# A change to a kernel

A Trainium2 kernel in raw Bass for eight cores. Each change is traced through the code before it is run; then its result is given, and at the end why.

## The inputs

From the reference program:

~~~python
kernel_name = 'mk_seq_preln_d1_jaxref_2048_92a719'
~~~

The reference program's inputs, by name, type and shape, before any split over the cores:

~~~text
L0_attn_x: float32 [8, 2048, 2048]
L0_attn_Wq: float32 [2048, 2048]
L0_attn_Wk: float32 [2048, 512]
L0_attn_Wv: float32 [2048, 512]
L0_attn_Wproj: float32 [2048, 2048]
L0_attn_q_gain: float32 [16]
L0_attn_q_A: float32 [2048, 16]
L0_attn_q_B: float32 [16, 2048]
L0_attn_k_A: float32 [2048, 16]
L0_attn_k_B: float32 [16, 512]
L0_attn_v_A: float32 [2048, 16]
L0_attn_v_B: float32 [16, 512]
L0_attn_p_A: float32 [2048, 16]
L0_attn_p_B: float32 [16, 2048]
L0_ffn_W_up: float32 [8192, 2048]
L0_ffn_W_gate: float32 [8192, 2048]
L0_ffn_W_down: float32 [2048, 8192]
~~~

## The kernel

This version passes the check below. Parts that the changes do not touch are left out, as marked.

~~~python
import numpy as np
from contextlib import ExitStack
import concourse.bass as bass
import concourse.mybir as mybir
from concourse.bass_utils import run_bass_kernel_spmd
F32 = mybir.dt.float32
BF16 = mybir.dt.bfloat16
I32 = mybir.dt.int32
AF = mybir.ActivationFunctionType
ALU = mybir.AluOpType
AX = mybir.AxisListType
B, T, D = 8, 2048, 2048
H, HKV, HD = 16, 4, 128
KV = HKV * HD
RANK = 16
DE = 8192
NT = T // 128
ND = D // 128
EPS_LN = 1e-5
EPS_RMS = float(np.finfo(np.float32).eps)
GAIN_MAX = 5.0
ENGS = ("sync", "gpsimd", "tensor", "vector", "scalar")
MAIN = {"tensor": "pe", "vector": "dv", "scalar": "ac", "gpsimd": "po"}
class Ctx:
    def __init__(self, handles):
        self.ops = {e: [] for e in ENGS}
        self.cnt = {}
        self.h = handles
        self.met = {}
    def new_sem(self, make, *names):
        for name in names:
            if name not in self.h:
                self.h[name] = make(name)
            self.cnt[name] = 0
    def wait(self, eng, *tokens):
        for tok in tokens:
            if tok is None:
                continue
            sem, tgt = tok
            assert 0 < tgt <= self.cnt[sem]
            if self.met.get((eng, sem), 0) >= tgt:
                continue
            self.met[eng, sem] = tgt
            h = self.h[sem]
            self.ops[eng].append(lambda e, h=h, tgt=tgt: e.wait_ge(h, tgt))
    def op(self, eng, fn, sem=None, inc=True):
        if not inc:
            self.ops[eng].append(fn)
            return None
        sem = sem or MAIN[eng]
        h = self.h[sem]
        self.cnt[sem] += 1
        self.ops[eng].append(lambda e, fn=fn, h=h: fn(e).then_inc(h, 1))
        return sem, self.cnt[sem]
    def dma(self, eng, sem, out, in_):
        h = self.h[sem]
        self.cnt[sem] += 16
        self.ops[eng].append(
            lambda e, o=out, i=in_, h=h: e.dma_start(
                out=o() if callable(o) else o, in_=i).then_inc(h, 16))
        return sem, self.cnt[sem]
    def now(self, sem):
        return (sem, self.cnt[sem]) if self.cnt[sem] else None
    def barrier(self):
        for eng in ENGS:
            self.wait(eng, *[self.now(s) for s in self.cnt if s not in ("gp", "gd")])
def make_consts():
    inv_freq = (1.0 / (np.float32(10000.0) **
                       (np.arange(0, 64, 2, dtype=np.float32) / np.float32(64.0))))
    freqs = np.arange(T, dtype=np.float32)[:, None] * inv_freq[None, :]
    def tiles(a):
        return np.ascontiguousarray(
            a.astype(np.float32).reshape(NT, 128, 32).transpose(1, 0, 2).reshape(128, 512))
    ident = np.eye(128, dtype=np.float32)
    r = np.arange(128)
    neg = np.where(r[None, :] <= r[:, None], 0.0, -1e30).astype(np.float32)
    return dict(cos=tiles(np.cos(freqs)), sin=tiles(np.sin(freqs)), ident=ident,
                neg=neg, negt=np.ascontiguousarray(neg.T), ones=np.ones((128, 128), np.float32))
def build_program():
    nc = bass.Bass("TRN2", target_bir_lowering=False)
    C = make_consts()
    def inp(name, shape):
        return nc.dram_tensor(name, shape, F32, kind="ExternalInput").ap()
# ... lines 84 to 97 left out
    outT = nc.dram_tensor("outT", [D, T], F32, kind="ExternalOutput").ap()
    y_dram = nc.dram_tensor("y_scr", [4, 128, 16, 512], BF16, kind="Internal").ap()
    acc_d = nc.dram_tensor("acc_scr", [D, T], F32, kind="Internal").ap()
# ... lines 101 to 103 left out
    neg_d = nc.inline_tensor(C["neg"], "negc").ap()
    negt_d = nc.inline_tensor(C["negt"], "negtc").ap()
    ones_d = nc.inline_tensor(C["ones"], "onesc").ap()
    made, sems = {}, {}
    with ExitStack() as outer:
        def tensor(stack, make, name, shape, dt):
            if name not in made:
                made[name] = stack.enter_context(make(name, shape, dt))
            return made[name]
        def emit(general):
            ctx = Ctx(sems)
            ctx.new_sem(lambda n: outer.enter_context(nc.semaphore(n)),
                    "pe", "dv", "ac", "po", "gp", "gd", "cst", "cs2",
                        "wc0", "wc1", "wc2", "wc3", "wc4", "wc5", "wc6", "wc7",
                        "wc8", "wc9", "wc10", "wc11", "wc12", "bm0", "bm1",
                        "xs0", "xs1", "pw0", "pw1", "pw2", "gns", "ys0", "ys1",
                        "wp0", "wp1", "wp2", "wp3", "pab", "ld0", "ld1", "ld2",
                        "yl0", "yl1", "xl0", "xl1", "xl2", "xl3", "xl4",
                        "xo0", "xo1", "xo2", "xo3", "xo4",
                        "al0", "al1", "al2", "as0", "as1", "as2")
            wait, op, dma = ctx.wait, ctx.op, ctx.dma
            def sbo(name, shape, dt):
                return tensor(outer, nc.sbuf_tensor, name, shape, dt)
            slabA_h = sbo("slabA", [128, ND * T], BF16)
            slabA = slabA_h[:].rearrange("p (dt t) -> p dt t", dt=ND)
            id_bf = sbo("id_bf", [128, 128], BF16)
            ones_f = sbo("ones_f", [128, 128], F32)
            epsc = sbo("epsc", [128, 4], F32)
            scl = sbo("scl", [128, 16], F32)
            tots = sbo("tots", [128, 4], F32)
            pacc = sbo("pacc", [128, 320], F32)
            jm_f = sbo("jm_f", [128, 128], F32)
            ya_h = sbo("ya", [128, 512], BF16)
            ya = ya_h[0:48, :]
            pa_h = sbo("pa", [128, 768], BF16)
            pa = pa_h[:].rearrange("p (k r) -> p k r", k=ND)
            pb = sbo("pb", [48, 1024], BF16)
            op("vector", lambda e: e.memset(epsc[:, 0:1], EPS_LN))
            op("vector", lambda e: e.memset(epsc[:, 1:2], 128.0 * EPS_RMS))
            eps_set = op("vector", lambda e: e.memset(pacc[:], 0.0))
            wait("scalar", eps_set)
            jm_set = op("vector", lambda e: e.memset(jm_f[:], 1.0 / D))
            pieces = [(mi, src[k][:, h * 1024:(h + 1) * 1024], mi * 128 - 64 + 2 * k + h)
                      for mi, src in ((1, w_up), (2, w_gate))
                      for k in range(64) for h in range(2)]
            piece_next = [0]
            pend = []
            def abs_load(s, slots, sems, frees):
                n = piece_next[0]
                if n >= len(pieces):
                    return
                piece_next[0] += 1
                mi, src, col = pieces[n]
                wait("sync", frees[s])
                ld = dma("sync", sems[s], slots[s], src)
                pend.append((slots[s], col, ld, s))
            def abs_sum(eng, slots, sems, frees):
                buf, col, ld, s = pend.pop(0)
                wait(eng, ld)
                if eng == "scalar":
                    frees[s] = op("scalar", lambda e: e.activation(
                        buf, buf, AF.Abs, accum_out=pacc[:, col:col + 1]))
                else:
                    frees[s] = op("vector", lambda e: e.tensor_reduce(
                        pacc[:, col:col + 1], buf, AX.X, ALU.add, apply_absolute_value=True))
                abs_load(s, slots, sems, frees)
            frs = ExitStack()
            def sb(name, shape, dt):
                return tensor(frs, nc.sbuf_tensor, name, shape, dt)
            NCH = 12
# ... lines 174 to 194 left out
            NV = NT + 1
# ... lines 196 to 198 left out
            NP_ = 8
# ... lines 200 to 226 left out
            TO = [0, 1, 2, 3, 15, 4, 14, 5, 13, 6, 12, 7, 11, 8, 10, 9]
            G = tensor(frs, nc.psum_tensor, "gps", [128, 1536], F32)
            S = tensor(frs, nc.psum_tensor, "sps", [128, 1536], F32)
            Y = tensor(frs, nc.psum_tensor, "yps", [128, 1024], F32)
            TB = S[:, 1024:1536]
# ... lines 232 to 235 left out
            def rbank(i):
                return S[:, i * 512:(i + 1) * 512] if i < 3 else G[:, 1024:1536]
            def rbank_bf(i):
                return rbank(i).bitcast(BF16)
# ... lines 240 to 250 left out
            def load_w(g, c):
                i = (8 * g + c) % NCH
                wait("gpsimd", w_free[i])
                w_tok[g, c] = dma("gpsimd", "wc%d" % i, wch[i].rearrange("p d n -> p (d n)"),
                                  w_qkv[g, c])
# ... lines 256 to 259 left out
            def load_b(g):
                s = g % 2
                wait("gpsimd", zb, bm_free[s])
                dma("gpsimd", "bm%d" % s, bm[s][0:16, 0:512], b_q[:, g * 512:(g + 1) * 512])
                dma("gpsimd", "bm%d" % s, bm[s][16:32, 512:640], b_k[:, g * 128:(g + 1) * 128])
                bm_tok[g] = dma("gpsimd", "bm%d" % s, bm[s][32:48, 640:768],
                                b_v[:, g * 128:(g + 1) * 128])
# ... lines 267 to 275 left out
            pab = dma("gpsimd", "pab", pb[32:48, :], b_p[:, 1024:2048])
            wait("tensor", gns)
            gmm = op("tensor", lambda e: e.matmul(
                TB[:, 0:16], ones_f[0:1, :], gn[:], start=True, stop=True))
            wait("vector", gmm)
            for g in range(HKV):
                op("vector", lambda e, g=g: e.tensor_copy(
                    gv[:, 5 * g:5 * g + 4], TB[:, 4 * g:4 * g + 4]))
                gvs = op("vector", lambda e, g=g: e.memset(
                    gv[:, 5 * g + 4:5 * g + 5], float(HD) ** 0.5))
            wait("vector", gns)
            a = op("vector", lambda e: e.tensor_reduce(
                mx[0:1, 0:1], gn[:], AX.X, ALU.max, apply_absolute_value=True))
# ... lines 289 to 315 left out
            def unit_banks(g, t):
                u = g * NT + TO.index(t)
                return (2 * u) % 3, (2 * u + 1) % 3
# ... lines 319 to 343 left out
            def unit_sq_q(g, t):
                bq, bk = unit_banks(g, t)
                wait("scalar", unit_tok[g, t, 0], sq_free)
                op("scalar", lambda e: e.activation(sq[:, 0:512], G[:, bq * 512:(bq + 1) * 512],
                                                    AF.Square))
            def unit_sq_k(g, t):
                bq, bk = unit_banks(g, t)
                vt = (g * NT + TO.index(t)) % NV
                assert vf_owner.get(vt) in y_posted
                vf_owner[vt] = g, t
                gk = G[:, bk * 512:bk * 512 + 256]
                wait("scalar", unit_tok[g, t, 1])
                unit_ready[g, t] = op("scalar", lambda e: e.activation(sq[:, 512:768], gk,
                                                                       AF.Square))
                wait("scalar", vf_free[vt])
                vf_tok[g, t] = op("scalar", lambda e: e.activation(
                    vf[:, vt, :], gk[:, 128:256], AF.Copy))
            def unit_ss(g, t):
                nonlocal sq_free, lss_free
                vt = (g * NT + TO.index(t)) % NV
                wait("vector", unit_ready[g, t], lss_free, mq_free)
                sq_free = op("vector", lambda e: e.reduce_sum(
                    ss[:, 0:6], sq[:].rearrange("p (h c) -> p h c", h=6), axis=AX.X))
                wait("vector", sq_free)
                m = op("vector", lambda e: e.tensor_scalar(ss[:, 6:7], ss[:, 5:6], 1e-24, None,
                                                           ALU.max))
                wait("vector", m, vf_free[vt])
                wv_tok[g, t] = op("vector", lambda e: e.reciprocal(wv[:, vt:vt + 1], ss[:, 6:7]))
                lss_free = wv_tok[g, t]
            def unit_ln(g, t):
                wait("scalar", sq_free, mq_free)
                a = op("scalar", lambda e: e.activation(lss[:, 0:5], ss[:, 0:5], AF.Ln,
                                                        bias=epsc[:, 1:2], scale=1.0))
                wait("scalar", a)
                unit_ready[g, t] = op("scalar", lambda e: e.activation(
                    lss[:, 0:5], lss[:, 0:5], AF.Exp, bias=0.0, scale=-0.5))
# ... lines 380 to 427 left out
            def unit_transpose(g, t, i, free):
                s = TO.index(t) % 2
                assert g == 0 or q_read[t] == g - 1
                out = rbank_bf(i)
                wait("tensor", cst, free, *unit_ready[g, t])
                for h in range(5):
                    tp = op("tensor", lambda e, h=h: e.transpose(
                        out[:, h * 128:(h + 1) * 128], qb[s][:, h, :], id_bf[:]))
                qb_free[s] = unit_end[0] = unit_ready[g, t] = tp
            def unit_evict(g, t, i):
                src = rbank_bf(i)
                wait("vector", unit_ready[g, t], qT_free[t], kv_free[g % 2])
                qT_tok[g, t] = op("vector", lambda e: e.tensor_copy(qT[:, t, :], src[:, 0:512]))
                kT_tok[g, t] = op("vector", lambda e: e.tensor_copy(
                    kT[g % 2][:, t * 128:(t + 1) * 128], src[:, 512:640]))
                return kT_tok[g, t]
# ... lines 444 to 447 left out
            def ln_load(j):
                s = j % 2
                wait("sync", x_free[s])
                rows = slice(TO[j] * 128, (TO[j] + 1) * 128)
                if s == 0:
                    ld = dma("sync", "xs0", xs[0], xb[rows, :])
                else:
                    dma("sync", "xs1", xs[1], xb[rows, 0:1024])
                    ld = dma("sync", "xs1", xs1b, xb[rows, 1024:2048])
                xl_tok[j] = ld
            def ln_halves(j):
                return ([xs[0][:, 0:1024], xs[0][:, 1024:2048]], [xs[1], xs1b])[j % 2]
            def ln_stats(j):
                halves = ln_halves(j)
                wait("vector", xl_tok[j], ln_mv[0])
                for k in range(4):
                    m = op("vector", lambda e, k=k: e.bn_stats(
                        st6[:, k, :], halves[k // 2][:, (k % 2) * 512:(k % 2 + 1) * 512]))
                wait("vector", m, ln_mv[1])
                return op("vector", lambda e: e.bn_aggr(mv[:, 0:2], st6[:]))
            def ln_rstd(m):
                wait("scalar", m)
                a = op("scalar", lambda e: e.activation(mv[:, 2:3], mv[:, 1:2], AF.Ln,
                                                        bias=epsc[:, 0:1], scale=1.0))
                wait("scalar", a)
                return op("scalar", lambda e: e.activation(mv[:, 3:4], mv[:, 2:3], AF.Exp,
                                                           bias=0.0, scale=-0.5))
            def ln_shift(a):
                wait("vector", a)
                ln_mv[0] = op("vector", lambda e: e.scalar_tensor_tensor(
                    mv[:, 4:5], mv[:, 0:1], -1.0, mv[:, 3:4], ALU.mult, ALU.mult))
            def ln_norm(j):
                s = j % 2
                halves = ln_halves(j)
                wait("scalar", ln_mv[0], xnb_free[s], xl_tok[j])
                for k in range(2):
                    a = op("scalar", lambda e, k=k: e.activation(
                        xnb[s][:, k * 1024:(k + 1) * 1024], halves[k], AF.Identity,
                        bias=mv[:, 4:5], scale=mv[:, 3:4]))
                ln_mv[1] = x_free[s] = a
                return a
            def ln_transpose(j, xn_tok):
                s = j % 2
                ps = S_bf if s else Y_bf
                wait("tensor", cst, xn_tok)
                for dt in range(ND):
# ... lines 494 to 506 left out
            def ln_lowrank(j, toks):
                nonlocal t_free
                js = slice(TO[j] * 128, (TO[j] + 1) * 128)
                wait("tensor", *toks)
                wait("tensor", t_free)
                for dt in range(ND):
                    tp = op("tensor", lambda e, dt=dt: e.matmul(
                        TB[0:48, 0:128], aq[:, dt, :], slabA[:, dt, js],
                        start=(dt == 0), stop=(dt == ND - 1)), inc=(dt == ND - 1))
                wait("vector", tp)
                t_free = xat_tok[TO[j]] = op("vector", lambda e: e.tensor_copy(
                    xat[:, js], TB[0:48, 0:128]))
            ln_tok = {}
            ev_tok = {}
            pw_free = [None, None, None]
            pw_args = (pw, ("pw0", "pw1", "pw2"), pw_free)
            ABS_0 = NT - 3
            def unit_finish(j):
                t = TO[j]
                unit_ss(0, t)
                unit_ln(0, t)
                unit_qk(0, t)
                unit_rot(0, t)
            st = ln_stats(0)
            for k in range(NT + 3):
                if k == 9:
                    for c in range(NCH - 8):
                        load_w(1, c)
                if 1 <= k <= NT:
                    ev_tok[k - 1] = ln_transpose(k - 1, ln_tok[k - 1])
                if k >= 3:
                    unit_finish(k - 3)
                if k < NT:
                    ln_shift(ln_rstd(st))
                    ln_tok[k] = ln_norm(k)
                    if k + 2 < NT:
                        ln_load(k + 2)
                t = TO[k - 2] if 2 <= k <= NT + 1 else None
                if t is not None:
                    xnT_tok[t] = ev_tok[k - 2][0]
                    wait("tensor", *ev_tok[k - 2])
# ... lines 548 to 553 left out
                if k == 1:
                    start_at["vector"] = len(ctx.ops["vector"])
                if k + 1 < NT:
                    st = ln_stats(k + 1)
                if t is not None:
                    while next(mms):
                        pass
                    unit_sq_k(0, t)
                if k >= 3:
                    unit_transpose(0, TO[k - 3], 2, t_free)
                    t_free = unit_evict(0, TO[k - 3], 2)
                if k == 5:
                    abs_load(2, *pw_args)
                elif 5 < k:
                    abs_sum("scalar", *pw_args)
            pairs = []
            for g in range(HKV):
                for qt in TO:
                    ks = [qt] + [k for k in TO if k < qt]
                    for i, kt in enumerate(ks):
                        pairs.append((g, qt, kt, i == 0, i == qt))
            NPAIR = len(pairs)
            PER = NPAIR // HKV
            LAG = 3
            ABS_A = 222
            W_LATE = 8
            def yts0():
                return made["xreg"][:, 0:4096].bitcast(BF16)
            def attention(general):
                nonlocal rab_free
                ring = [0, 1, 2]
                r_free = [ev_tok[NT - 1][1], ev_tok[NT - 1][1], t_free, None]
                bank_of = {}
                wait("scalar", xnb_free[0], xnb_free[1])
                p_free = [None] * NP_
                y_free = [None, None]
                y_slot = [0, 0]
                y_of = {}
                s_tok, p_tok = {}, {}
                yb_held = {}
# ... lines 594 to 601 left out
                dsh_free = [None]
                for_act, for_dve, for_pool, for_bank = [], [], [], []
                next_slot = []
                def turn():
                    ring.append(ring.pop(0))
                    return ring[-1]
                def due(queue, n):
                    for i, (slot, fn) in enumerate(queue):
                        if slot <= n:
                            queue.pop(i)
                            fn(n)
                            return True
                    return False
# ... lines 615 to 647 left out
                def scores(n):
                    g, qt, kt, first, last = pairs[n]
                    i = bank_of[n] = turn()
                    if general and first:
                        shift(n)
                    bank = rbank(i)
# ... lines 654 to 670 left out
                def soft(n):
                    g, qt, kt, first, last = pairs[n]
                    p = pr[n % NP_]
                    wait("scalar", s_tok[n], p_free[n % NP_])
                    a = op("scalar", lambda e: e.activation(
                        p, rbank(bank_of[n]), AF.Exp))
                    r_free[bank_of[n]] = a
                    p_tok[n] = a
# ... lines 679 to 698 left out
                def y_place():
                    return len(y_of) % 2 if len(ring) == 4 else 0
# ... lines 701 to 717 left out
                def late(slot, k):
                    return 2 * k if slot >= PER * (HKV - 1) else k
                def tm_read(slot):
                    for tile in open_tiles:
                        if tile[5] is y_reduce:
                            tile[1](slot)
                def y_product(tile, slot):
                    nonlocal tm_free
                    tm_read(slot)
                    g, qt, m = tile[2:5]
                    u = g * NT + TO.index(qt)
                    vb = vf[:, u % NV, :].unsqueeze(1).to_broadcast([128, 4, 128])
                    wait("gpsimd", m, vf_tok[g, qt], tm_free, rab_free)
                    tile[4] = op("gpsimd", lambda e: e.tensor_tensor(tm, t1s[u % 2][:], vb,
                                                                     ALU.mult))
                    tile[0] = slot + late(slot, 2)
                    tile[1] = lambda n: y_reduce(tile, n)
                    tile[5] = y_reduce
# ... lines 736 to 768 left out
                    def transpose(n):
                        if yb_held.get(pos) is transpose:
                            y_transpose(g, qt, m)
                    yb_held[pos] = transpose
                    for_bank.append((slot + late(slot, 6), transpose))
                def y_transpose(g, qt, yb_tok):
                    pos = (g * NT + TO.index(qt)) % 4
                    yb_held.pop(pos)
                    yb = ybs[pos]
                    i = turn()
                    out = rbank_bf(i)
                    wait("tensor", r_free[i], yb_tok)
                    for h in range(4):
                        tp = op("tensor", lambda e, h=h: e.transpose(
                            out[:, h * 128:(h + 1) * 128], yb[:, h, :], id_bf[:]))
                    rd[pos] = tp
                    next_slot.append(lambda: y_evict(g, qt, i, tp))
                def y_evict(g, qt, i, tp):
                    b, r = divmod(qt, 4)
                    k = (0, 0, 1, 1)[b]
                    wait("scalar", tp, ys_free[k], ys_first[0])
                    r_free[i] = op("scalar", lambda e: e.activation(
                        yst[k][:, :, r * 128:(r + 1) * 128],
                        rbank_bf(i)[:, 0:512].rearrange("p (h c) -> p h c", h=4), AF.Copy))
                    done = ys_done[b] = ys_done.get(b, 0) + 1
                    if done % 4 == 0:
                        wait("sync", r_free[i])
                        ys_free[k] = ys_tok[b] = dma(
                            "sync", "ys%d" % k, y_dram[b][:, 4 * g:4 * g + 4, :], yst[k][:])
                def place_unit(g, t):
                    i = turn()
                    unit_transpose(g, t, i, r_free[i])
                    def evict():
                        r_free[i] = unit_evict(g, t, i)
                    next_slot.append(evict)
                def unit_steps(g, t, part):
                    def do_qk(n):
                        unit_qk(g, t)
                        if (g, t) == (HKV - 1, TO[-1]):
                            ring.insert(0, 3)
                            r_free[3] = g_free[2]
                            y_free[1] = mq_read[0]
                        for_pool.append((n + 1, do_rot))
                    def do_rot(n):
                        tm_read(n)
                        unit_rot(g, t)
                        for_bank.append((n + 6, lambda m: place_unit(g, t)))
                    def do_ln(n):
                        unit_ln(g, t)
                        for_dve.insert(0, (n + 1, do_qk))
                    def do_ss(n):
                        unit_ss(g, t)
                        for_act.insert(0, (n + 1, do_ln))
                    def do_sq_k(n):
                        unit_sq_k(g, t)
                        for_dve.insert(0, (n + 1, do_ss))
                    if part == 0:
                        for_act.append((0, lambda n: unit_sq_q(g, t)))
                    else:
                        for_act.append((0, do_sq_k))
                def units():
                    for g in range(1, HKV):
                        for t in TO:
                            part = 0
                            for w in unit_mms(g, t):
                                if w:
                                    yield w
                                else:
                                    unit_steps(g, t, part)
                                    part += 1
                def tile_step(n, step):
                    for tile in open_tiles:
                        if tile[0] <= n and tile[5] is step:
                            tile[1](n)
                            return True
                    return False
                stream = units()
                done_mm, n_abs, n_av, bank_slot = 0, ABS_0, 0, 0
                for s in range(2):
                    abs_load(s, *pw_args)
                UNIT_W = NT * 51
                n = -1
                while n < NPAIR or n_av < NPAIR:
                    n += 1
                    g, r = divmod(n, PER)
                    if r == 0 and g < HKV - 1:
                        for c in range(8):
                            if (g + 1, c) not in w_tok:
                                load_w(g + 1, c)
                        load_b(g + 1)
                    if r in (20, 40, 60, 80) and g + 2 < HKV:
                        load_w(g + 2, r // 20 - 1)
                    while next_slot:
                        next_slot.pop(0)()
                    if n < NPAIR:
                        scores(n)
                    if n >= bank_slot and due(for_bank, n):
                        bank_slot = n + 2
                    if g < HKV - 1:
                        want = UNIT_W * g + max(0, min(
                            UNIT_W, (r - W_LATE + 1) * UNIT_W // (PER - W_LATE)))
                        while done_mm < want:
                            done_mm += next(stream)
                    if g == HKV - 1:
                        for _ in stream:
                            pass
                    if n < NPAIR:
                        soft(n)
                    due(for_pool, n) or tile_step(n, y_finish) or tile_step(n, y_product)
                    ends = []
                    for _ in range(2):
                        if n_av < NPAIR and n_av <= n - LAG:
                            if pairs[n_av][3] and n - n_av < NP_ - 1 and n < y_slot[y_place()]:
                                break
                            ends.append(weigh(n_av, n))
                            n_av += 1
                    lag = 0
                    if n < NPAIR and not (r < 10 and g < HKV - 1):
                        lag = (ABS_0 + n * (ABS_A - ABS_0) // (3 * PER) if g < HKV - 1 else
                               ABS_A + (r + 1) * (256 - ABS_A) // PER) - n_abs
                    if not due(for_act, n) and lag > 1:
                        abs_sum("scalar", *pw_args)
                        n_abs += 1
                        lag -= 1
                    step = due(for_dve, n) or tile_step(n, y_reduce)
                    busy = step or next_slot or any(ends)
                    if n > 8 and lag > 0 and (not busy or lag > 3):
                        abs_sum("vector", *pw_args)
                        n_abs += 1
                    for fn in ends:
                        if fn:
                            fn()
                    if n == PER * (HKV - 1) + 2:
                        wait("gpsimd", gemm_end[HKV - 1])
                        for i in range(16):
                            dma("gpsimd", "wp%d" % (i // 4), slabA_h[:, i * 2048:(i + 1) * 2048],
                                w_p[i])
                    if n == PER * (HKV - 1) + 90:
                        wait("sync", unit_end[0], ys_tok[0], kv_free[0])
                        yl_tok[0] = dma("sync", "yl0", yts0,
                                        y_dram[0].rearrange("p i t -> p (i t)"))
                while pend:
                    abs_sum("vector", *pw_args)
                assert not for_act and not for_pool and piece_next[0] == 256
                while next_slot:
                    next_slot.pop(0)()
                while open_tiles:
                    open_tiles[0][1](n)
                ring[:] = [0]
                early = [rab_free, p_free[(NPAIR - 1) % NP_], *pw_free]
                banks = [y_free[1], y_free[1], r_free[3], None, r_free[1], r_free[2],
                         y_free[0], y_free[0]]
                def last_transpose():
                    pos = next(iter(yb_held))
                    yb_held[pos](n)
                    next_slot.pop(0)()
                    return len(yb_held)
                def front_done():
                    assert not yb_held
                    return [*early, *ys_free, *r_free, *rd.values()]
                return early, banks, last_transpose, front_done
            front_early, front_bank, last_transpose, front_done = attention(general)
            front_end = [None]
            end_at = {e: len(ctx.ops[e]) for e in ENGS}
            counts = {k: v for k, v in ctx.cnt.items() if k not in ("gp", "gd")}
            frs.close()
            def sk(name, shape, dt):
                return tensor(outer, nc.sbuf_tensor, name, shape, dt)
            slabB_h = sk("slabB", [128, ND * T], BF16)
            slabB = slabB_h[:].rearrange("p (s dt t) -> p s dt t", s=4, dt=ND)
            X = sk("xreg", [128, 18432], F32)
            ps = tensor(outer, nc.psum_tensor, "accps", [128, 4096], F32)
            def bank(i):
                return ps[:, i * 512:(i + 1) * 512]
            def xf(kb, n):
                return X[:, kb * 256:kb * 256 + n]
            def xh(kb, n):
                return X[:, kb * 256:kb * 256 + n // 2].bitcast(BF16)
            NB = 4
            PB = [0, 3, 1, 2]
# ... lines 949 to 951 left out
            late = slabB_h[:, 3 * 8192:4 * 8192].bitcast(F32)
            places = [xf(32 + 8 * i, 2048) for i in range(4)] + [late[:, 2048:4096]]
            sqs = [xf(64, 512), xf(66, 512)]
            accS, accQ = xf(68, 512), xf(70, 512)
            TBANK = [1, 2, 4, 5, 6]
            def xm(s, i):
                return places[(4 * s + i // 4) % 5][:, (i % 4) * 512:(i % 4 + 1) * 512]
            add_tok, apply_tok, sum_tok, sq_tok = {}, {}, {}, {}
            blk_end = [None] * NB
            stat_tok, rstd_tok, m2_free = [None] * NB, [None] * NB, [None] * NB
            xl_tok, xo_tok, mm_tok = {}, {}, {}
            tmp_free = [None, None]
            ya_bank_free = [None]
            ya_tok = [None]
            def load_y(s):
                wait("sync", *front_early)
                if s >= 2:
                    wait("sync", blk_end[s - 2])
                yl_tok[s] = dma("sync", "yl%d" % (s % 2), yts[s % 2]
                                .rearrange("p i t -> p (i t)"),
                                y_dram[PB[s]].rearrange("p i t -> p (i t)"))
            def load_x(s, g):
                n = 4 * s + g
                if n >= 5:
                    o, h = divmod(n - 5, 4)
                    wait("sync", apply_tok[o, 4 * h + 3], xo_tok[o, h], sq_tok[o, 4 * h + 3],
                         sum_tok[o, 4 * h + 3])
                wait("sync", *(front_end if n else front_early))
                xl_tok[s, g] = dma(
                    "sync", "xl%d" % (n % 5), places[n % 5].rearrange("p (i t) -> p i t", i=4),
                    xT[g * 512:(g + 1) * 512, PB[s] * 512:(PB[s] + 1) * 512]
                    .rearrange("(i p) t -> p i t", p=128))
            def lowrank_y(s):
                wait("tensor", pab, yl_tok[s], ya_bank_free[0], front_bank[0])
                for k in range(ND):
                    tp = op("tensor", lambda e, k=k: e.matmul(
                        bank(0)[0:48, :], pa[:, k, :], yts[s % 2][:, k, :],
                        start=(k == 0), stop=(k == ND - 1)), inc=(k == ND - 1))
                wait("scalar", tp, blk_end[s - 1] if s else None)
                ya_tok[0] = ya_bank_free[0] = op("scalar", lambda e: e.activation(
                    ya, bank(0)[0:48, :], AF.Copy))
            def proj_mm(s, i):
                n = s * ND + i
                bk = bank(TBANK[n % 5])
                if n >= 5:
                    wait("tensor", add_tok[divmod(n - 5, ND)])
                else:
                    wait("tensor", front_bank[TBANK[n]])
                wait("tensor", ("wp%d" % (i // 4), 64), yl_tok[s])
                for k in range(ND):
                    op("tensor", lambda e, k=k: e.matmul(
                        bk, wpj[:, i, k, :], yts[s % 2][:, k, :],
                        start=(k == 0), stop=False), inc=False)
                wait("tensor", ya_tok[0])
                r = 32 * (i // 8)
                mm_tok[s, i] = op("tensor", lambda e: e.matmul(
                    bk, pb[r:r + 16, (i % 8) * 128:(i % 8 + 1) * 128], ya[r:r + 16, :],
                    start=False, stop=True))
                if i == ND - 1:
                    blk_end[s] = mm_tok[s, i]
            def proj_post(s, i):
                bk = bank(TBANK[(s * ND + i) % 5])
                g = i // 4
                x = xm(s, i)
                wait("vector", xl_tok[s, g], mm_tok[s, i])
                m = add_tok[s, i] = op("vector", lambda e: e.tensor_tensor(x, bk, x, ALU.add))
                wait("scalar", m)
                wait("gpsimd", m)
                if i == 0:
                    if s >= 1:
                        wait("scalar", stat_tok[s - 1])
                    a = op("scalar", lambda e: e.activation(accQ, x, AF.Square))
                else:
                    wait("scalar", sum_tok[s, i - 2] if i >= 3 else
                         (sum_tok[s - 1, ND - 1] if s else None))
                    a = op("scalar", lambda e: e.activation(sqs[i % 2], x, AF.Square))
                sq_tok[s, i] = a
                p = None
                if i == 1:
                    if s >= 1:
                        wait("gpsimd", stat_tok[s - 1], m2_free[s - 1])
                    p = op("gpsimd", lambda e: e.tensor_tensor(accS, xm(s, 0), x, ALU.add))
                elif i >= 2:
                    wait("gpsimd", sum_tok[s, i - 1])
                    p = op("gpsimd", lambda e: e.tensor_tensor(accS, accS, x, ALU.add))
                if i >= 1:
                    wait("gpsimd", a)
                    p = op("gpsimd", lambda e: e.tensor_tensor(accQ, accQ, sqs[i % 2], ALU.add))
                sum_tok[s, i] = p
                if i % 4 == 3:
                    wait("sync", m)
                    c = PB[s] * 512
                    xo_tok[s, g] = dma(
                        "sync", "xo%d" % ((4 * s + g) % 5),
                        acc_d[g * 512:(g + 1) * 512, c:c + 512]
                        .rearrange("(i p) t -> p i t", p=128),
                        places[(4 * s + g) % 5].rearrange("p (i t) -> p i t", i=4))
            def temps(s):
                if s < NB - 1:
                    return [late[:, 0:512], late[:, 512:1024]], late[:, 1024:1536]
                return sqs, accS
            def stats(s):
                m2 = temps(s)[1]
                wait("tensor", sum_tok[s, ND - 1], sq_tok[s, ND - 1], jm_set)
                wait("tensor", apply_tok[s - 1, ND - 1] if s else None, *front_end)
                s1 = op("tensor", lambda e: e.matmul(
                    bank(3), jm_f[:], accS, start=True, stop=True))
# ... lines 1059 to 1070 left out
            def apply(s, i):
                tp = temps(s)[0][i % 2]
                wait("vector", rstd_tok[s], sum_tok[s, ND - 1], tmp_free[i % 2],
                     blk_end[s] if s == NB - 1 else None)
                m = op("vector", lambda e: e.tensor_tensor(tp, xm(s, i), bank(3), ALU.subtract))
                wait("vector", m)
                tmp_free[i % 2] = apply_tok[s, i] = op("vector", lambda e: e.tensor_tensor(
                    slabB[:, s, i, :], tp, bank(7), ALU.mult))
            tot_tok = {}
            def finish_scale(mi, lo, n, bk):
                wait("vector", ctx.now("ac"))
                m = op("vector", lambda e: e.reduce_sum(
                    tots[:, mi:mi + 1], pacc[:, lo:lo + n], axis=AX.X))
                wait("tensor", m)
                tp = op("tensor", lambda e: e.matmul(
                    bk[:, 0:1], ones_f[:], tots[:, mi:mi + 1], start=True, stop=True))
                wait("vector", tp)
                m = op("vector", lambda e: e.tensor_scalar(
                    scl[:, mi:mi + 1], bk[:, 0:1], 1.0 / (DE * D), 1e-8, ALU.mult, ALU.add))
                wait("vector", m)
                op("vector", lambda e: e.tensor_scalar(
                    scl[:, 4 + mi:5 + mi], scl[:, mi:mi + 1], 0.5, None, ALU.mult))
                m = op("vector", lambda e: e.tensor_scalar(
                    scl[:, 8 + mi:9 + mi], scl[:, mi:mi + 1], -0.5, None, ALU.mult))
                wait("vector", m)
                return m
            SA, SB, SC = xf(0, 2048), xf(16, 2048), xf(32, 2048)
# ... lines 1098 to 1100 left out
            NC, CE = 4, 16
# ... lines 1102 to 1108 left out
            NPAN = len(panels)
            MI = {"down": 0, "up": 1, "gate": 2}
# ... lines 1111 to 1119 left out
            def panel_src(k):
                kind, c, j = panels[k]
                if kind == "up":
                    return w_up[c * CE + j]
                if kind == "gate":
                    return w_gate[c * CE + j]
                return w_down[c * ND + j]
            def place(k):
                return 0 if k < 3 else (k - 2) % 3
            def load_panel(k):
                s = place(k)
                if k == 0:
                    wait("sync", blk_end[2])
                elif k < 3:
                    wait("sync", quant_tok[k - 1])
                elif k == 3:
                    wait("sync", blk_end[3])
                elif k == 4:
                    wait("sync", apply_tok[3, 15], xo_tok[3, 3])
# ... lines 1139 to 1141 left out
            def quant(k):
# ... lines 1143 to 1145 left out
                if k < 2:
                    wait("vector", blk_end[2])
                elif k == 2:
                    wait("vector", blk_end[3])
                else:
                    wait("vector", pan_tok[k - 3][3])
# ... lines 1152 to 1156 left out
            def load_acc(c, d):
                n = c * ND + d
                s = n % 3
                wait("gpsimd", *acc_free[s])
                if c >= 1:
                    wait("gpsimd", as_tok[n - ND])
                al_tok[n] = dma("gpsimd", "al%d" % s, accs[s], acc_d[d * 128:(d + 1) * 128, :])
            def mm_panel(k, tcs=(0, 1, 2, 3), before=()):
# ... lines 1165 to 1168 left out
                for tc in tcs:
# ... lines 1170 to 1176 left out
                    for dt in range(16):
                        if kind == "down" and j == 0 and dt == 15:
                            wait("tensor", hid_last[tc])
                        mov = hid[:, dt, tc * 512:(tc + 1) * 512] if kind == "down" else \
                            slabB[:, tc, dt, :]
                        pan_tok[k][tc] = op("tensor", lambda e, tc=tc, dt=dt, mov=mov: e.matmul(
                            bank(st_ + tc), tern[s][:, dt * 128:(dt + 1) * 128], mov,
                            start=(dt == 0), stop=(dt == 15)), inc=(dt == 15))
            def evict_panel(k, tcs=(0, 1, 2, 3)):
                kind, c, j = panels[k]
                st_ = (k % 2) * 4
                for tc in tcs:
# ... lines 1189 to 1194 left out
                    elif kind == "gate":
# ... lines 1196 to 1198 left out
                        silu_used[tc] = hid_last[tc] = evict[k][tc]
                    else:
                        n = c * ND + j
                        a = n % 3
# ... lines 1203 to 1209 left out
                if kind == "down":
                    n = c * ND + j
                    a = n % 3
                    dst = outT if c == NC - 1 else acc_d
                    wait("gpsimd", evict[k][3])
                    as_tok[n] = dma("gpsimd", "as%d" % a, dst[j * 128:(j + 1) * 128, :], accs[a])
# ... lines 1216 to 1218 left out
            down_next = [0]
            down_pend = []
            def down_load():
                i = down_next[0]
                down_next[0] += 1
                s = i % 3
                wait("sync", *acc_free[s])
                down_pend.append((i, s, dma("sync", "pw%d" % s, accs[s], w_down[i])))
            def down_sum():
                i, s, ld = down_pend.pop(0)
                wait("scalar", ld)
                a = op("scalar", lambda e: e.activation(accs[s], accs[s], AF.Abs,
                                                        accum_out=pacc[:, i:i + 1]))
                acc_free[s] = [a]
            load_x(0, 0)
            load_y(1)
            early = []
            for s in range(NB):
                if 1 <= s < NB - 1:
                    load_y(s + 1)
                lowrank_y(s)
                if s == 0:
                    left = 1
                    for i in range(5):
                        proj_mm(s, i)
                        if i >= 1 and left:
                            left = last_transpose()
                    while left:
                        left = last_transpose()
                    front_end[:] = front_done()
                    for g in range(1, 4):
                        load_x(0, g)
                    load_x(1, 0)
                    for i in range(5):
                        proj_post(s, i)
                else:
                    for i in range(3):
                        proj_mm(s, i)
                    stats(s - 1)
                    for i in range(ND):
                        apply(s - 1, i)
                        if i == 3:
                            load_x(s, 1)
                            proj_post(s, 0)
                        elif i == 7:
                            load_x(s, 2)
                            proj_post(s, 1)
                            proj_post(s, 2)
                            proj_mm(s, 3)
                            proj_mm(s, 4)
                        elif i == 11:
                            load_x(s, 3)
                            proj_post(s, 3)
                            proj_mm(s, 5)
                    if s + 1 < NB:
                        load_x(s + 1, 0)
                    proj_post(s, 4)
                    proj_post(s, 5)
                for i in range(5 if s == 0 else 6, ND):
                    proj_mm(s, i)
                    proj_post(s, i)
                    if s == 0 and i == 8:
                        up_s = finish_scale(1, 64, 128, bank(0))
                        gate_s = finish_scale(2, 192, 128, bank(0))
                        ya_bank_free.append(gate_s)
                    if s == NB - 1 and i in (6, 9, 12):
                        if early:
                            quant(len(early) - 1)
                        load_panel(len(early))
                        early.append(i)
            load_panel(3)
            mm_panel(0, (0, 1))
            stats(NB - 1)
            mm_panel(0, (2,))
            mm_panel(1, (0, 1, 2))
            evict_panel(0, (0, 1, 2))
            for i in range(4):
                apply(NB - 1, i)
            quant(2)
            mm_panel(2, (0, 1, 2))
            for i in range(4, ND):
                apply(NB - 1, i)
            evict_panel(1, (0, 1, 2))
            ln2_done = apply_tok[NB - 1, ND - 1]
            xo_last = [xo_tok[NB - 1, g] for g in range(4)]
            acc_free[:] = [[ln2_done, *xo_last] for _ in range(3)]
            wait("tensor", ln2_done)
# ... lines 1306 to 1308 left out
            DOWN_AT = 28
            for k in range(NPAN):
# ... lines 1311 to 1324 left out
                if k >= 2:
                    mm_panel(k, (3,) if k == 2 else (0, 1, 2, 3), before=before)
                    evict_panel(k)
                while down_next[0] < min(64, (k + 1) * 64 // (DOWN_AT - 2)):
                    down_load()
                    if len(down_pend) > 2:
                        down_sum()
                if k == DOWN_AT - 2:
# ... lines 1333 to 1337 left out
        full, g0, g1, g_cnt, _, _ = emit(True)
        assert f_cnt == g_cnt and f0 == g0
        for e in ENGS:
            assert len(fast[e]) - f1[e] == len(full[e]) - g1[e]
        def run(eng):
            def body(e):
# ... lines 1344 to 1346 left out
                    e.wait_ge(sems["dv"], flag_set[1])
# ... lines 1348 to 1367 left out
def _group_major(wq, wk, wv):
    w = np.concatenate([wq.reshape(D, 4, 512), wk.reshape(D, 4, 128),
                        wv.reshape(D, 4, 128)], axis=2)
    return np.ascontiguousarray(
        w.reshape(8, 2, 128, 4, 768).transpose(3, 0, 2, 1, 4).reshape(4, 8, 128, 1536))
def _panels_in(w):
    return np.ascontiguousarray(
        w.reshape(64, 128, 16, 128).transpose(0, 3, 2, 1).reshape(64, 128, 2048))
def _panels_down(w):
    return np.ascontiguousarray(
        w.reshape(16, 128, 4, 16, 128).transpose(2, 0, 4, 3, 1).reshape(64, 128, 2048))
# ... lines 1379 to 1404 left out
~~~

## The check

Each version is built for the chip and then run in the instruction-level simulator with its race detector on. The run must end, and the outputs must be finite and agree with the reference within bounds. A version can fail by a data race, a semaphore race, a deadlock, NaN or inf, wrong values, a read of memory that it has not written, or a refusal by the build. The simulator fills memory that was never written with NaN and refuses most reads of bytes that still belong to an earlier tile. The race detector takes semaphore waits and drains, with what follows from them, as order. Queue order serves between TensorE's matmuls and transposes, except in the row-tile case below; on another engine it does not order a compute instruction's write after an earlier compute instruction's read, whatever the distance. It also counts as data races, when nothing orders them, two engines on one PSUM bank and 32-partition quadrant, reads included; two matmuls from different row tiles of one tiling mode into one bank and quadrant; and two Pool instructions in which different Q7 cores both read or both write the same 16 partitions, the cores being counted from each operand's start partition. A wait on an engine's compute instruction covers its earlier compute instructions. Most reads of SBUF or PSUM bytes last written under another tensor's name are refused, padding included.

## Change 1, to the kernel above

~~~diff
--- before.py
+++ after.py
@@ -116,7 +116,7 @@
                     "pe", "dv", "ac", "po", "gp", "gd", "cst", "cs2",
                         "wc0", "wc1", "wc2", "wc3", "wc4", "wc5", "wc6", "wc7",
                         "wc8", "wc9", "wc10", "wc11", "wc12", "bm0", "bm1",
-                        "xs0", "xs1", "pw0", "pw1", "pw2", "gns", "ys0", "ys1",
+                        "xs0", "xs1", "pw0", "pw1", "pw2", "gns", "pw3", "ys0", "ys1",
                         "wp0", "wp1", "wp2", "wp3", "pab", "ld0", "ld1", "ld2",
                         "yl0", "yl1", "xl0", "xl1", "xl2", "xl3", "xl4",
                         "xo0", "xo1", "xo2", "xo3", "xo4",
@@ -146,11 +146,11 @@
             pieces = [(mi, src[k][:, h * 1024:(h + 1) * 1024], mi * 128 - 64 + 2 * k + h)
                       for mi, src in ((1, w_up), (2, w_gate))
                       for k in range(64) for h in range(2)]
-            piece_next = [0]
+            piece_next, piece_end = [0], [0]
             pend = []
             def abs_load(s, slots, sems, frees):
                 n = piece_next[0]
-                if n >= len(pieces):
+                if n >= piece_end[0]:
                     return
                 piece_next[0] += 1
                 mi, src, col = pieces[n]
@@ -520,6 +520,8 @@
             ev_tok = {}
             pw_free = [None, None, None]
             pw_args = (pw, ("pw0", "pw1", "pw2"), pw_free)
+            ABS_A, ABS_F = 174, 214
+            piece_end[0] = ABS_F
             ABS_0 = NT - 3
             def unit_finish(j):
                 t = TO[j]
@@ -575,7 +577,6 @@
             NPAIR = len(pairs)
             PER = NPAIR // HKV
             LAG = 3
-            ABS_A = 222
             W_LATE = 8
             def yts0():
                 return made["xreg"][:, 0:4096].bitcast(BF16)
@@ -885,7 +886,7 @@
                     lag = 0
                     if n < NPAIR and not (r < 10 and g < HKV - 1):
                         lag = (ABS_0 + n * (ABS_A - ABS_0) // (3 * PER) if g < HKV - 1 else
-                               ABS_A + (r + 1) * (256 - ABS_A) // PER) - n_abs
+                               ABS_A + (r + 1) * (ABS_F - ABS_A) // PER) - n_abs
                     if not due(for_act, n) and lag > 1:
                         abs_sum("scalar", *pw_args)
                         n_abs += 1
@@ -909,7 +910,7 @@
                                         y_dram[0].rearrange("p i t -> p (i t)"))
                 while pend:
                     abs_sum("vector", *pw_args)
-                assert not for_act and not for_pool and piece_next[0] == 256
+                assert not for_act and not for_pool and piece_next[0] == ABS_F
                 while next_slot:
                     next_slot.pop(0)()
                 while open_tiles:
@@ -982,7 +983,7 @@
                     xT[g * 512:(g + 1) * 512, PB[s] * 512:(PB[s] + 1) * 512]
                     .rearrange("(i p) t -> p i t", p=128))
             def lowrank_y(s):
-                wait("tensor", pab, yl_tok[s], ya_bank_free[0], front_bank[0])
+                wait("tensor", pab, yl_tok[s], *ya_bank_free, front_bank[0])
                 for k in range(ND):
                     tp = op("tensor", lambda e, k=k: e.matmul(
                         bank(0)[0:48, :], pa[:, k, :], yts[s % 2][:, k, :],
@@ -1231,11 +1232,28 @@
                                                         accum_out=pacc[:, i:i + 1]))
                 acc_free[s] = [a]
             load_x(0, 0)
-            load_y(1)
+            def piece_args(s):
+                return ([xf(16 * ((s + 1) % 2) + 4 * i, 1024) for i in range(4)],
+                        ("pw0", "pw1", "pw2", "pw3"), piece_free)
+            piece_free = [None] * 4
+            def block_pieces(s, i):
+                args = piece_args(s)
+                if i == 0:
+                    piece_end[0] = ABS_F + 14 * (s + 1)
+                    piece_free[:] = [blk_end[s - 1]] * 4 if s else [None] * 4
+                    if s == 0:
+                        wait("sync", *front_early)
+                    for k in range(4):
+                        abs_load(k, *args)
+                for _ in range(2):
+                    if i >= 2 and pend:
+                        abs_sum("scalar", *args)
+                if i == 10:
+                    assert not pend
+                    wait("sync", *piece_free)
+                    load_y(s + 1)
             early = []
             for s in range(NB):
-                if 1 <= s < NB - 1:
-                    load_y(s + 1)
                 lowrank_y(s)
                 if s == 0:
                     left = 1
@@ -1251,6 +1269,7 @@
                     load_x(1, 0)
                     for i in range(5):
                         proj_post(s, i)
+                        block_pieces(s, i)
                 else:
                     for i in range(3):
                         proj_mm(s, i)
@@ -1274,10 +1293,15 @@
                         load_x(s + 1, 0)
                     proj_post(s, 4)
                     proj_post(s, 5)
+                    if s < NB - 1:
+                        for i in range(6):
+                            block_pieces(s, i)
                 for i in range(5 if s == 0 else 6, ND):
                     proj_mm(s, i)
                     proj_post(s, i)
-                    if s == 0 and i == 8:
+                    if s < NB - 1:
+                        block_pieces(s, i)
+                    if s == NB - 2 and i == 14:
                         up_s = finish_scale(1, 64, 128, bank(0))
                         gate_s = finish_scale(2, 192, 128, bank(0))
                         ya_bank_free.append(gate_s)
~~~

### Trace

1. Diff in order.
   - Semaphore `pw3` is added.
   - `piece_end` replaces `len(pieces)` as the limit in `abs_load`.
   - `ABS_A, ABS_F = 174, 214` and `piece_end[0] = ABS_F` are set before the layer-norm loop. The old `ABS_A = 222` goes, and the lag formula and the assert use `ABS_F`.
   - `lowrank_y` waits on `*ya_bank_free`.
   - The early `load_y` calls go. `block_pieces(s, i)` loads 14 weight pieces per block into the idle y buffer (`xf`, 16 KiB), sums them on scalar, then calls `load_y(s + 1)` at i == 10.
   - `finish_scale` on bank 0 moves from block 0, i == 8, to block 2, i == 14.

2. Piece count. `pieces` has 2*64*2 = 256 entries. Attention takes 214, and three blocks take 14 each: 214 + 42 = 256. `piece_end` is 228, 242, 256. The columns are 64..191 for mi=1 and 192..319 for mi=2, the ranges `finish_scale` reads.

3. Attention pace. At k == 5 one piece is loaded. k = 6..18 gives 13 sums, matching `ABS_0` = 13, so 14 are loaded and 1 is pending. Two more loads give 16 loaded, 3 pending. PER = 136. At the start of the last group the target is 174, and at r = 135 it is 214. Sums run only when `lag > 1` (scalar) or `lag > 0` (vector), so `n_abs` never passes 214 and `pend` is never popped empty. The drain loop calls `abs_load` too, so `piece_next` ends at 214 and the assert holds. `piece_end` is set before the first `abs_load`, so that load is not skipped.

4. Block trips. At i == 0 four loads go to slots 0..3. Two sums per call from i = 2 make 14 sums over i = 2..8. Each sum reloads its slot until the limit, giving ten more loads. At i = 10 `pend` is empty and the assert holds. Block 0 calls i = 0..4, then 5..15. Blocks 1 and 2 call 0..5, then 6..15. So `load_y(1)`, `load_y(2)` and `load_y(3)` are each emitted once, before the `lowrank_y` that reads their token.

5. Placement. `16 * ((s + 1) % 2) + 4 * i` gives kb 16, 20, 24, 28 for s = 0 and 2, and kb 0, 4, 8, 12 for s = 1. Each piece is 1024 fp32 = 4 KiB, so slots abut without overlap. `yts0` is the first 16 KiB. The line defining `yts[1]` is left out. With `places` starting at kb 32, the free place for it is kb 16..32. The block's own y lies in `yts[s % 2]`, so the pieces use the other buffer. `places`, `sqs`, `accS` and `accQ` start at kb 32 and above.

6. Does a piece overwrite y still being read? Block 1 writes `yts[0]`. `piece_free[:] = [blk_end[s - 1]] * 4` makes sync wait for the last matmul of block 0, and earlier TensorE reads complete in program order before it. Block 2 waits `blk_end[1]` for `yts[1]` likewise. Block 0 writes old front memory. Sync waits `front_early`, the wait the old `load_y(1)` used, and has already waited `front_end` at `load_x(0, 1)`. Closed.

7. Does `load_y(s + 1)` overtake a sum? `wait("sync", *piece_free)` covers the last sum of each slot, and a wait on those scalar tokens covers earlier ones. The Abs activation is in place, so its read and write both finish with that token. `load_y` also waits `blk_end[s - 1]` for s+1 >= 2. DMA completion order is not assumed: every piece DMA was waited by scalar through `ld`.

8. Semaphores. The Trainium skill's DMA page warns about two DMAs in flight on one semaphore. Each slot has its own `pw` semaphore, and a reload waits `frees[s]`, a scalar op that follows the wait on `ld`. From attention to block 0, `front_early` contains `pw_free`. Between blocks the i == 10 wait serves. The later `down_load` on `pw0..pw2` is issued from sync after that wait in block 2. `yl1` is incremented by `load_y(3)` after `blk_end[1]`, which follows tensor's wait on `yl_tok[1]`. No shared count remains open.

9. Deadlock? In block 0 the sync queue holds `load_x(0,1..3)` and `load_x(1,0)` before any piece. A reload at i waits on scalar, which waits on `sum_tok` (gpsimd) and `add_tok` (vector), which need matmuls and x loads already queued. In block 1 pieces follow `load_x(2, 0)`, which needs `apply_tok[0, 15]`, emitted earlier and independent of them. `lowrank_y(1)` waits for `yl_tok[1]`, whose predecessors need block 0 only. No cycle.

10. `finish_scale` at (2, 14). All sums end at i = 8, and `wait("vector", ctx.now("ac"))` covers scalar's columns. Vector's own columns from attention are ordered by tokens: `pw_free` to sync, to x loads, to vector's `xl_tok` wait; `apply` also waits on later vector tokens. Bank 0 was last read by scalar in `lowrank_y(2)`, and tensor has waited `ya_tok[0]` in `proj_mm`. The second scale matmul waits for a vector op issued after the first scale's waited ops. `lowrank_y(3)` overwrites bank 0 only after `gate_s` through `*ya_bank_free`. `up_s` and `gate_s` exist before the first `quant` in block 3.

11. Did something depend on the old position? `lowrank_y(1)` needs scalar's read of bank 0, given by `ya_bank_free[0]`. Vector's first front-memory writes in `apply(0, i)` wait `rstd_tok`, which on the name is a scalar result of `stats`; tensor there waited `*front_end` and `sq_tok[0, 15]`. The middle of `stats` is left out. The removed ac wait is older than these.

12. Fast and general emissions. The tail lengths must match. New tail waits target counts above those at the end of attention, or `front_early`, already waited by `load_x(0, 0)`; deduplication should be alike. `f_cnt == g_cnt` depends on the scalar/vector choice in attention, taken from `busy` and queues. `general` enters the printed lines through `shift(n)`; `shift` and `weigh` are left out or partly so. The printed count excludes `gp` and `gd`.

13. Operand legality. Abs on fp32 SBUF with an SBUF accumulator is an existing form. The DMA is fp32 to fp32 [128, 1024]. All writes and y reads are under the name `xreg`. `quant` and `load_panel` regions follow `blk_end[2]`, after block 1's pieces and `load_y(2)` in kb 0..16.

14. Forecast: no fault follows from the printed lines. The riskiest new access is `load_y(s + 1)` over the piece slots, closed by `wait("sync", *piece_free)`, with the first piece loads closed by `blk_end[s - 1]`. The remaining doubt is the equality assert across emissions and the hidden lines. The version is expected to pass.

Verdict before the run: it passes the check (chance of passing: 90 in 100).

### Result

The version passed the check. It also gave the right result on a Trainium2 chip.

## Why change 1 passed

A near version failed with a data race:

~~~text
PsumBankConflict: PSUM bank conflict (core 0): DVE READ(accps) and the earlier PE WRITE(accps) both use PSUM bank 0, partitions 0-31, and nothing orders them: the earlier instruction is PE instruction #6921 and engine DVE is only synchronized with PE instructions through #6902.
Prior Instruction I-20009 :  PE Matmult out=[dt.float32@accps_set:[[4096, 48], [1, 512]]] in=[dt.bfloat16@xreg_set+8704:[[36864, 128], [1, 512]], dt.bfloat16@pa_set+48:[[768, 128], [1, 48]]] start_tensor_calc=False stop_tensor_calc=False tile_size=(128, 64) tile_position=(0, 0) 
[cut]
~~~

From that version to this one:

~~~diff
--- before.py
+++ after.py
@@ -984,5 +984,5 @@
                     .rearrange("(i p) t -> p i t", p=128))
             def lowrank_y(s):
-                wait("tensor", pab, yl_tok[s], ya_bank_free[0], front_bank[0])
+                wait("tensor", pab, yl_tok[s], *ya_bank_free, front_bank[0])
                 for k in range(ND):
                     tp = op("tensor", lambda e, k=k: e.matmul(
~~~

The riskiest place is PSUM bank 0 at the end of block 2. `finish_scale` now runs at `s == NB - 2 and i == 14`. In its gate call VectorE reads `bk[:, 0:1]` in bank 0. TensorE then has only `proj_mm(2, 15)` before `lowrank_y(3)` writes `bank(0)[0:48, :]`. `proj_mm(2, 15)` waits `add_tok[2, 10]`, which was issued before that read. `ya_bank_free[0]` holds the scalar token of `lowrank_y(2)`, and `gate_s` sits in entry 1. Only `*ya_bank_free` makes TensorE wait for it.

The near version waited on entry 0 alone. Its message names a PE write reading `xreg_set+8704` and `pa_set+48`, which is k = 1 of the y buffer at kb 16, so `lowrank_y(3)`. VectorE is synchronized through #6902. The 17 matmuls of `proj_mm(2, 15)` and two of `lowrank_y(3)` lead exactly to #6921, so the read is likely the gate one.

The deciding rule is in the check and the message: two engines on one bank and quadrant need an order. The Trainium skill's PSUM page calls such a collision a hardware error.

The passing kernel also waited on entry 0 only. There `finish_scale` came after (0, 8), and `proj_mm(0, 14)` waited `add_tok[0, 9]`, a later vector op.

The trace in hindsight. The forecast was right. Step 10 decided it: `gate_s` reaches `lowrank_y(3)` through `*ya_bank_free`. It did not spell out that `proj_mm(2, 15)` gives no cover.

Step 11 is false at "Vector's first front-memory writes in `apply(0, i)`". `proj_post(0, 0)` writes `x` in `xreg` earlier, after `xl_tok[0, 0]`, whose load waited `front_early`. Step 5 is loose in placing all of `places` at kb 32 and above: its fifth entry, `late[:, 2048:4096]`, lies in `slabB`, also clear of the pieces.

The result settles the doubts of steps 12 and 14 about the equality assert across emissions. Steps 5, 11 and 12 leaned on left-out lines. The message's offset 8704 = 8192 + 512 confirms step 5's guess that `yts[1]` starts at kb 16.

To carry over. When a PSUM read is moved later in a kernel, recheck whether the next TensorE write to that bank still waits on a token issued at or after the read, since unrelated waits may have covered the old position.
